# A change to a kernel

A Trainium2 kernel in raw Bass. Each change is traced through the code before it is run; then its result is given, and at the end why.

## The inputs

From the reference program:

~~~python
kernel_name = 'mk_metaformer_d2_conv_nchw128_r4_ab1854'
~~~

The reference program's inputs, by name, type and shape:

~~~text
x: float32 [2, 32, 64, 64]
L0_conv_e0b0c1: float32 [32, 32, 3, 3]
L0_conv_e0b0c2: float32 [32, 32, 3, 3]
L0_conv_e0b1c1: float32 [32, 32, 3, 3]
L0_conv_e0b1c2: float32 [32, 32, 3, 3]
L0_conv_e1b0c1: float32 [32, 32, 3, 3]
L0_conv_e1b0c2: float32 [32, 32, 3, 3]
L0_conv_e1b0ds: float32 [32, 32, 1, 1]
L0_conv_e1b1c1: float32 [32, 32, 3, 3]
L0_conv_e1b1c2: float32 [32, 32, 3, 3]
L0_conv_e2b0c1: float32 [32, 32, 3, 3]
L0_conv_e2b0c2: float32 [32, 32, 3, 3]
L0_conv_e2b0ds: float32 [32, 32, 1, 1]
L0_conv_e2b1c1: float32 [32, 32, 3, 3]
L0_conv_e2b1c2: float32 [32, 32, 3, 3]
L0_conv_dec0w: float32 [32, 32, 2, 2]
L0_conv_dec1w: float32 [32, 32, 2, 2]
L0_ffn_gate_w: float32 [16, 32]
L0_ffn_gate_b: float32 [16]
L0_ffn_weight1: float32 [16, 33, 128]
L0_ffn_weight2: float32 [16, 129, 32]
L1_conv_Wv: float32 [32, 32]
L1_conv_bv: float32 [32]
L1_conv_Wom: float32 [32, 108]
L1_conv_bom: float32 [108]
L1_conv_Wo: float32 [32, 32]
L1_conv_gamma: float32 [32]
L1_conv_beta: float32 [32]
L1_conv_Wc: float32 [32, 32]
L1_ffn_gate_w: float32 [16, 32]
L1_ffn_gate_b: float32 [16]
L1_ffn_weight1: float32 [16, 33, 128]
L1_ffn_weight2: float32 [16, 129, 32]
~~~

## The kernel

This version passes the check below. Parts that the changes do not touch are left out, as marked.

~~~python
import itertools
from contextlib import ExitStack
import numpy as np
import concourse.bass as bass
from concourse import mybir
F32 = mybir.dt.float32
I32 = mybir.dt.int32
ALU = mybir.AluOpType
ACT = mybir.ActivationFunctionType
AX_X = mybir.AxisListType.X
NI, C, HW = 2, 32, 64
R = 4
NY = HW // R
COLS = NI * NY * HW
BANK = 512
NQ = COLS // BANK
EXP, TOPK, HID = 16, 8, 128
# ... lines 18 to 20 left out
G, K, CG = 4, 9, 8
SHIFT0 = -65
NSHIFT = 130
SPAN = 8
MAX_SPANS = (NSHIFT + SPAN - 1) // SPAN
MAX_PAIRS = NSHIFT // 2 + 1
# ... lines 27 to 29 left out
SLOTS = K + 1
TAPS = K * HW
VROWS = HW + SPAN - 1
VN = VROWS * CG
PY = TOP_SHIFT + VROWS
PX = TOP_SHIFT + 6 + 1 + HW
PROW = PY * CG
# ... lines 37 to 42 stand in the diff
S1 = ["e0b0c1", "e0b0c2", "e0b1c1", "e0b1c2", "e1b0c2", "e1b1c1", "e1b1c2", "e2b0c2", "e2b1c1", "e2b1c2"]
S2 = ["e1b0c1", "e2b0c1"]
DS = ["e1b0ds", "e2b0ds"]
# ... lines 46 to 49 left out
    at, out = 0, {}
# ... lines 51 to 61 left out
def constants():
# ... lines 63 to 88 left out
    steps = SHIFT0 + np.arange(NSTEPS)
    low = np.where(steps > SHIFT0, steps, FAR)
    put("steps", np.tile(np.concatenate([low, steps]), (128, 1)))
    put("shift", np.tile(-(SHIFT0 + np.arange(NSHIFT + 14)), (128, 1)))
    put("unit", np.stack([2 * p + 1, 2 * p], axis=1))
    put("span", np.tile(SPAN * np.arange(MAX_SPANS), (128, 1)))
# ... lines 95 to 113 stand in the diff
        def sb(name, shape, dt=F32):
            return ctx.enter_context(nc.sbuf_tensor(name, shape, dt))
        def sem(name):
            return ctx.enter_context(nc.semaphore(name))
        planes = nc.dram_tensor("planes", [NI * G * PLANE], F32, kind="Internal").ap()
        X = sb("X", [128, COLS])
        cst = sb("cst", [128, NCST])
        Wo_bd = sb("Wo_bd", [128, 128])
        Wc_bd = sb("Wc_bd", [128, 128])
# ... lines 123 to 129 stand in the diff
        ranges = sb("ranges", [1, 4 * G], I32)
        counts = sb("counts", [1, G], I32)
        arena = sb("arena", [128, 47300])
        def area(at, n):
            return arena[:, at:at + n]
# ... lines 135 to 137 left out
        ident = const("ident")
# ... lines 139 to 153 left out
        SQ = area(21248, COLS)
        U = area(23296, COLS)
# ... lines 156 to 176 left out
        OM = area(0, 108 * HW).rearrange("p (j y) -> p j y", y=HW)
        VAL4 = area(6912, 2048).rearrange("p (g y c) -> p g y c", g=G, c=CG)
        SMP = area(6912, 2048)
        HY = SPAN * SLOTS * HW
        hy = area(8960, 2 * HY)
        PAD = 0
        ax = area(19200, 4 * SLOTS * HW).rearrange("p (b j t) -> p b j t", b=2, j=2)
        hys = [area(8960 + at, 2 * HY) for at in (HW, 0)]
        axs = [area(19200 + at, 4 * SLOTS * HW).rearrange("p (b j t) -> p b j t", b=2, j=2) for at in (HW, 0)]
# ... lines 186 to 197 left out
        unit_taps = area(46292, G * MAX_SPANS)
# ... lines 199 to 209 left out
        row_ends = area(44100, 72).rearrange("p (h a k) -> p h a k", h=2, k=K)
        ends = area(44172, 8).rearrange("p (h g) -> p h g", h=2)
        zero_bank = area(44200, BANK)
        own_shift = area(46640, SPAN + 4)
# ... lines 214 to 219 stand in the diff
        T1 = ctx.enter_context(nc.psum_tensor("T1", [128, BANK], F32))
        x_in, ln_cst_in, cst_in, raw_in, small_in = [sem("x_in0"), sem("x_in1")], sem("ln_cst_in"), sem("cst_in"), sem("raw_in"), sem("small_in")
        ffn_in = sem("ffn_in")
# ... lines 223 to 227 left out
        ln_std, ln_rstd, ln_out = sem("ln_std"), sem("ln_rstd"), sem("ln_out")
# ... lines 229 to 245 left out
        d_seen, d_tr, d_spread, d_bc, d_rng, d_cmp = (sem("d_seen"), sem("d_tr"), sem("d_spread"), sem("d_bc"),
                                                      sem("d_rng"), sem("d_cmp"))
        d_cols, d_words, words_read = sem("d_cols"), sem("d_words"), sem("words_read")
        pads_zero, z_bank = sem("pads_zero"), sem("z_bank")
        hat_abs, hat_y, hy_ready, ax_ready, first_hats, own_shifts = (
            sem("hat_abs"), sem("hat_y"), sem("hy_ready"), sem("ax_ready"), sem("first_hats"), sem("own_shifts"))
        v_loaded = [sem("v_loaded0"), sem("v_loaded1")]
# ... lines 253 to 259 stand in the diff
        d_std, d_sc, d_bn, d_zs, d_wc = sem("d_std"), sem("d_sc"), sem("d_bn"), sem("d_zs"), sem("d_wc")
        stored = sem("stored")
        def bank(t, q):
            return t[:, q * BANK:(q + 1) * BANK]
# ... lines 264 to 267 left out
        def windows(t, n, y0, ny, step=1, dx=0, w=None):
# ... lines 269 to 295 left out
        raw_up = raw[:, RAW3 + 64:RAWN].rearrange("p (v l m) -> p v l m", v=2, l=2)
        W_ALL = 5 * 2 + 2 + 2 + 2 * R
        block = ctx.enter_context(nc.Block())
# ... lines 299 to 305 stand in the diff
            return psA[:, 1024 * b:1024 * b + 1024].rearrange("p (n s y) -> p n s y", n=NI, s=SPAN)
        def acc_bank(g):
            return ln_bank(g)[:, 0:BANK]
        def offsets(axis, g):
            return OM[:, (axis * G + g) * K:(axis * G + g + 1) * K, :].rearrange("p k y -> p (k y)")
        def hold(eng, value, lo, hi, reg=None, at_least=None, at_most=None):
            reg = reg or eng.alloc_register(f"held{next(held)}")
            if at_most is None and at_least is None:
                eng.reg_mov(reg, value)
                return eng.snap(reg, min_val=lo, max_val=hi)
            raw_value = scratch_of(eng)
            eng.reg_mov(raw_value, value)
            if at_most is not None:
                eng.reg_alu(reg if at_least is None else raw_value, eng.snap(raw_value), at_most, op=ALU.min)
            if at_least is not None:
                eng.reg_alu(reg, eng.snap(raw_value), at_least, op=ALU.max)
            return eng.snap(reg, min_val=lo, max_val=hi)
# ... lines 323 to 328 left out
        def registers(eng, *names):
            regs = {}
            for name in names:
                regs[name] = eng.alloc_register(name)
                eng.reg_mov(regs[name], 0)
            return regs
        def group_start(eng, g):
            found = []
            for i in (0, 2):
                reg = eng.alloc_register(f"start{next(held)}")
# ... lines 339 to 341 left out
        def group_counts(eng, g):
            reg = eng.alloc_register(f"counts{next(held)}")
# ... lines 344 to 349 left out
        def unit_word(eng, regs, at, name="word"):
            return load(eng, regs[name], words, at)
        def row_pairs(eng, word, reg):
            return hold(eng, word >> 16 & 15, 1, SPAN // 2, reg=reg)
        def tap_pairs(eng, word, reg):
            return hold(eng, word >> 12 & 15, 1, 5, reg=reg)
        def next_column(eng, regs, here, ic, nc):
            more = hold(eng, ic + 1 < nc, 0, 1, reg=regs["more"])
            rest = hold(eng, nc * -1 + MAX_SPANS, 0, MAX_SPANS - 1, reg=regs["rest"])
            return hold(eng, here + 1 + rest - more * rest, 0, G * MAX_SPANS, reg=regs["after"])
        UNIT = G * MAX_SPANS
        def following(eng, regs, g, ic, nc, own, after):
            more = hold(eng, ic + 1 < nc, 0, 1, reg=regs["more"]) if g < G - 1 else None
# ... lines 363 to 368 left out
        def load_ffn(sp, f):
# ... lines 370 to 377 left out
            sp.dma_start(gb, bass.AP(gate_b.tensor, f * EXP, [[0, 8], [1, EXP], [1, 1]])).then_inc(ffn_in, 16)
# ... lines 379 to 381 left out
        def dcn_sync(sp, l, regs):
# ... lines 383 to 386 left out
            else:
                for b in range(2):
                    sp.wait_ge(v_loaded[b], hold(sp, sp.snap(regs["units"]) * 16, 0, 1 << 20))
                    sp.sem_inc(sp_turn, 1)
# ... lines 391 to 401 left out
            def weighed(g, ip, ic):
# ... lines 403 to 405 left out
                sp.wait_ge(m_ready, sp.snap(regs["steps"]))
# ... lines 407 to 411 left out
            sp.dma_start(words.rearrange("p (i w) -> p i w", w=UNIT), unit_words[0:MAX_PAIRS, :]).then_inc(d_words, 16)
            group += [group_start(sp, g) for g in range(1, G)]
            sp.wait_ge(d_words, 16 * (l + 1))
            for g in range(G):
                xlo, ylo = group[g]
                after = group[g + 1] if g < G - 1 else None
# ... lines 418 to 429 left out
            sp.sem_inc(words_read, 1)
        @block.sync
        def _(sp):
            sp.dma_start(cst[:, 0:FIRST_CONST], consts[:, 0:FIRST_CONST]).then_inc(ln_cst_in, 16)
            for n in range(NI):
                for r in range(R):
                    src = bass.AP(x.tensor, n * C * HW * HW + r * HW, [[HW * HW, C], [R * HW, NY], [1, HW]])
                    sp.dma_start(X[32 * r:32 * r + 32, n * 1024:(n + 1) * 1024].rearrange(
                        "p (y x) -> p y x", x=HW), src).then_inc(x_in[n], 16)
# ... lines 439 to 446 left out
            sp.dma_start(tap_lut[:, :], tap_table).then_inc(small_in, 16)
            sp.dma_start(vecs[:, 0:1], bass.AP(gamma.tensor, 0, [[0, R], [1, C], [1, 1]])).then_inc(small_in, 16)
            sp.dma_start(vecs[:, 1:2], bass.AP(beta.tensor, 0, [[0, R], [1, C], [1, 1]])).then_inc(small_in, 16)
# ... lines 450 to 454 left out
            for q in range(NQ):
                sp.wait_ge(x_upd, 3 * NQ + q + 1)
                n, half = divmod(q, 2)
                for r in range(R):
                    dst = bass.AP(out.tensor, n * C * HW * HW + half * 8 * R * HW + r * HW,
                                  [[HW * HW, C], [R * HW, 8], [1, HW]])
                    sp.dma_start(dst, bank(X, q)[32 * r:32 * r + 32, :].rearrange("p (y x) -> p y x", x=HW))\
                        .then_inc(stored, 16)
# ... lines 463 to 495 stand in the diff
            pool.memset(area(7616, 896), 0.0).then_inc(w_zero, 1)
            pool.memset(Dw, 0.0).then_inc(w_zero, 1)
# ... lines 498 to 500 left out
            def scaled_copy(dst, src, by):
                if made[0]:
                    pool.wait_ge(w_ready, made[0])
                pool.tensor_scalar(dst, src, by, None, ALU.mult).then_inc(w_ready, 1)
# ... lines 505 to 523 left out
            pool.memset(zeros, 0.0).then_inc(zeroed, 1)
# ... lines 525 to 543 left out
        def banded_dve(dve):
            dve.wait_ge(w_zero, 1)
            dve.wait_ge(raw_in, 16 * R)
            for one in BANDS[1]:
                dst, src = band(1, *one)
                dve.tensor_scalar(dst, src, BN_S, None, ALU.mult).then_inc(t_ready, 1)
        def ln_bank(q):
            return [psW[:, 0], psW[:, 1], T0, T1][q]
        def ln_pe(pe, i, src, ready):
# ... lines 553 to 556 left out
            for q in range(NQ):
                pe.wait_ge(ln_sq, NQ * i + q + 1)
                for m in range(4 * q, 4 * q + 4):
                    mm = pe.matmul(ln_bank(q)[:, 4 * (m % 4):4 * (m % 4) + 4], SQ[:, 128 * m:128 * m + 128], const("chan_mean4"),
                                   start=True, stop=True, skip_group_check=True)
                mm.then_inc(ln_var, 1)
            for q in range(NQ):
                pe.wait_ge(ln_spread, NQ * i + q + 1)
                for m in range(4 * q, 4 * q + 4):
                    mm = pe.transpose(psA[:, 128 * m:128 * m + 128], SQ[:, 128 * m:128 * m + 128], ident)
                mm.then_inc(ln_wide, 1)
# ... lines 568 to 575 left out
        def ln_dve(dve, i, src, ready, dst, after=None):
# ... lines 577 to 597 left out
        def unet_pe(pe):
            pe.wait_ge(t_ready, 2 * R)
            pe.wait_ge(borders, 4 * (len(A) + len(B) + len(D)))
            def pair(ps, weights, moving, **flags):
                for h in range(2):
                    mm = pe.matmul(ps[64 * h:64 * h + 64], weights[h], moving[h], skip_group_check=True,
                                   tile_position=(0, 64 * h), **flags)
                return mm
            for j, (i, n, y0, ny) in enumerate(CHUNKS):
# ... lines 607 to 616 left out
                if name in S1:
                    v = S1.index(name)
                    for k in range(3):
                        mm = pair(ps, (T3[:, 0, v, k, :], T3[:, 1, v, k, :]), windows(src, n, y0, ny, 1, k),
                                  start=k == 0, stop=False)
                    if res is not None:
                        mm = pair(ps, (ident[:, 0:64], ident[:, 64:128]), windows(res, n, y0, ny, 1, 1),
                                  start=False, stop=True)
                    if ds_src is not None:
# ... lines 626 to 628 left out
                        mm = pair(ps, (w, w), x, start=False, stop=True)
                else:
                    pe.wait_ge(w_ready, W_ALL)
                    v = S2.index(name)
                    for b in range(2):
                        for k in range(3):
                            w = S3[:, b, v, k, :]
                            x = [windows(src, n, 2 * y0 + h, ny, 2, k, size)[b] for h in range(2)]
                            mm = pair(ps, (w, w), x, start=b == 0 and k == 0, stop=b == 1 and k == 2)
# ... lines 638 to 740 left out
        OB = FX[:, 396:460].rearrange("p (h o) -> p h o", h=2)
# ... lines 742 to 841 left out
        def ffn_dve(dve, f):
# ... lines 843 to 895 left out
            dve.tensor_tensor(own_pool, T1[:, 0:64].rearrange("p (j c) -> p j c", j=2),
                              const("parity").rearrange("p (j c) -> p j c", c=1).broadcast_to([128, 2, C]),
                              ALU.mult).then_inc(f_own, 1)
            dve.wait_ge(f_own, f + 1)
            dve.tensor_reduce(own_sum, own_pool.rearrange("p j c -> p c j"), AX_X, ALU.add).then_inc(f_sum, 1)
            dve.wait_ge(f_sum, f + 1)
            dve.wait_ge(f_rden, f + 1)
            dve.tensor_scalar(own_rep, own_sum.rearrange("p (a c) -> p a c", a=1).broadcast_to([128, 4, C]), rden, None,
                              ALU.mult).then_inc(f_rep, 1)
            dve.wait_ge(f_spread, f + 1)
            dve.tensor_tensor(pool_bd,
                              T0[:, 0:32].rearrange("p (a n e) -> p a n e", a=1, n=NI).broadcast_to([128, 4, NI, EXP]),
                              own[:, 8:72].rearrange("p (a n e) -> p a n e", a=4, n=1).broadcast_to(
                                  [128, 4, NI, EXP]), ALU.mult).then_inc(f_bd, 1)
            dve.wait_ge(f_h, f + 1)
            dve.tensor_tensor(hid_in, T1[0:32, 0:HID], W1b, ALU.add).then_inc(f_hb, 1)
# ... lines 912 to 920 left out
            for q in range(NQ):
                dve.wait_ge(f_y, NQ * f + q + 1)
                dve.tensor_tensor(bank(X, q), bank(X, q), bank(psA, q), ALU.add).then_inc(x_upd, 1)
# ... lines 924 to 929 left out
        def dcn_pe(pe, l, regs):
# ... lines 931 to 933 left out
            for i, (y0, ny) in enumerate(OM_GROUPS):
                q = 3 if i == 0 else 4
                if l == 0:
                    pe.wait_ge(ln_out, 2 * NQ + q)
# ... lines 938 to 942 left out
                for r in range(R):
                    rows = slice(32 * r, 32 * r + 32)
                    pe.matmul(om_bank(i, r)[:, 0:140 * ny], const("ones")[rows],
                              biases[rows, 0:ny, :].rearrange("p t j -> p (t j)"), start=True, stop=False,
                              skip_group_check=True, tile_position=(32 * r, 0))
                for t in range(ny):
                    for r in range(R):
                        rows = slice(32 * r, 32 * r + 32)
                        mm = pe.matmul(om_bank(i, r)[:, 140 * t:140 * t + 140], src[rows, 2 * HW * (y0 + t):2 * HW * (y0 + t + 1)], Wcat[rows, :],
                                       start=False, stop=t == ny - 1, skip_group_check=True, tile_position=(32 * r, 0))
                mm.then_inc(d_om, 1)
            pe.wait_ge(d_seen, 2 * (l + 1))
            for h in range(2):
                mm = pe.transpose(ln_bank(0)[0:72, 128 * h:128 * h + 128], seen[:, 72 * h:72 * h + 72], ident)
            mm.then_inc(d_tr, 1)
            def rest(bank_):
# ... lines 959 to 964 left out
            pe.matmul(ln_bank(1)[:, 0:144], const("ones", 72), spread_in.rearrange("p h j -> p (h j)"), start=True, stop=True,
                      skip_group_check=True).then_inc(d_bc, 1)
            clear(acc_bank(0))
            pe.wait_ge(d_cols, l + 1)
            clear(acc_bank(1))
            clear(acc_bank(2))
# ... lines 971 to 976 stand in the diff
            def sums(b, next_at):
                word = pe.snap(regs["word"], min_val=0, max_val=(1 << 23) - 1)
                row_pairs(pe, word, regs[f"rows{b}"])
                pairs = tap_pairs(pe, word, regs["pairs"])
                for n in range(NI):
                    at = 1024 * b + BANK * n
                    pe.matmul(psA[:, at:at + BANK], no_weight, no_value, start=True, stop=True,
                              skip_group_check=True)
                with pe.Fori(0, pairs):
                    for i, h in itertools.product(range(2), range(2)):
                        pe.wait_ge(p_ready, pe.snap(regs["taps"]) + (2 * i + h + 1))
                        pe.sem_inc(pe_turn, 1)
                        for n in range(NI):
                            rows = slice(64 * n, 64 * n + 64)
                            at = 1024 * b + BANK * n
                            mm = pe.matmul(psA[64 * h:64 * h + 64, at:at + BANK], ident[rows, rows], Pt[rows, i, h], start=False,
                                           stop=True, skip_group_check=True, tile_position=(64 * n, 64 * h))
                        mm.then_inc(w_sum, 1)
# ... lines 995 to 1000 stand in the diff
                        pe.wait_ge(m_ready, pe.snap(regs["steps"]) + (2 * i + h + 1))
                        pe.matmul(acc_bank(g)[64 * h:64 * h + 64], const("stack"), Mt[:, i, h], start=False, stop=True,
                                  skip_group_check=True, tile_position=(0, 64 * h)).then_inc(acc_sum, 1)
                    pe.reg_add(regs["steps"], regs["steps"], 4)
            unit_word(pe, regs, 0)
            for g in range(G):
                m, nc_ = group_counts(pe, g)
                with pe.Fori(0, nc_) as ic:
# ... lines 1009 to 1021 stand in the diff
                mm = pe.transpose(psA[:, 128 * b:128 * b + 128], SMP[:, 128 * b:128 * b + 128], ident)
                if b % 4 == 3:
                    mm.then_inc(d_turn, 1)
            pe.wait_ge(d_val, NQ * (l + 1))
            for q in range(NQ):
                pe.matmul(bank(psA, q), Wo_bd[:, :], bank(VAL, q), start=True, stop=True).then_inc(d_wo, 1)
# ... lines 1028 to 1033 left out
            if l == 1:
                for q in range(NQ):
                    pe.wait_ge(d_zs, q + 1)
                    pe.matmul(bank(psA, q), Wc_bd[:, :], bank(Zt, q), start=True, stop=True).then_inc(d_wc, 1)
        def val_out(k):
            return (VAL.rearrange("p (n b x) -> p b n x", n=NI, b=NY)[:, 4 * k:4 * k + 4],
                    bank(psA, k).rearrange("p (b n x) -> p b n x", b=4, n=NI))
        def smp_out(g):
            return (SMP.rearrange("p (y g c) -> p g y c", g=G, c=CG)[:, g],
# ... lines 1043 to 1049 stand in the diff
                    for dst, src in om_out(i, r):
                        act.activation(dst, src, ACT.Copy).then_inc(d_act, 1)
            planes_of = OM.rearrange("p j y -> p (j y)")
# ... lines 1053 to 1056 left out
            def hats(dst, src, column, done):
# ... lines 1058 to 1061 left out
                act.wait_ge(hat_abs, act.snap(regs["abses"]))
                if done is not ax_ready:
                    act.sem_inc(act_turn, 1)
                act.activation(dst, dst, ACT.Relu, bias=1.0, scale=-1.0).then_inc(done, 1)
            def pair_hats(b, g, column):
                hats(ax[:, b, :, HW:HW + TAPS], planes_of[:, bass.ds(g * TAPS, TAPS)], column, ax_ready)
            def row_hats(to, g, column, s0, n, done):
                dst = hy[:, bass.ds(to + s0 * (SLOTS * HW), n * SLOTS * HW)].rearrange("p (s t) -> p s t", s=n)
# ... lines 1070 to 1078 stand in the diff
            for k in range(4):
                row_hats(to, 0, own_at(2 * k), 2 * k, 2, first_hats)
            for b in range(2):
                pair_hats(b, 0, own_at(SPAN + 2 * b))
# ... lines 1083 to 1085 left out
            for g in range(G):
                xlo, ylo = group[g]
                after = group[g + 1] if g < G - 1 else None
# ... lines 1089 to 1094 stand in the diff
                        row_hats(to, ng, shift_at(ny + SPAN // 2 * half), SPAN // 2 * half, SPAN // 2, hat_y)
                    with act.Fori(1, m) as i:
                        for b in range(2):
                            x = hold(act, xlo + i * 4 + 2 * b, 0, TOP_SHIFT + 6, reg=regs["x"], at_most=TOP_SHIFT + 6)
# ... lines 1099 to 1103 left out
            act.wait_ge(acc_sum, act.snap(regs["steps"]) + LEAD)
# ... lines 1105 to 1123 left out
        def dcn_dve(dve, l, regs):
            if l == 0:
                dve.wait_ge(small_in, 16 * (4 * R + 3))
                rs = const("rowsel")
                for w, i in ((Wo_bd, 0), (Wc_bd, 1)):
                    dve.tensor_tensor(w[:, :].rearrange("p (r c) -> p r c", r=R),
                                      wraw[:, i, :].rearrange("p (r c) -> p r c", r=1).broadcast_to([128, R, C]),
                                      rs.rearrange("p (r c) -> p r c", c=1).broadcast_to([128, R, C]),
                                      ALU.mult).then_inc(bd_ready, 1)
                hy_pad = hy.rearrange("p (s k y) -> p s k y", k=SLOTS, y=HW)[:, :, PAD, :]
                ax_pad = ax.rearrange("p b j (k y) -> p (b j) k y", k=SLOTS)[:, :, PAD, :]
                dve.wait_ge(ln_out, 3 * NQ)
# ... lines 1136 to 1138 left out
                dve.sem_inc(hy_ready, 1)
            else:
                dve.wait_ge(hy_ready, dve.snap(regs["due"]) + 1)
                dve.sem_inc(dve_turn, 1)
                dve.wait_ge(ax_ready, dve.snap(regs["hats"]))
                dve.sem_inc(dve_turn, 1)
                for b in range(2):
                    dve.wait_ge(v_loaded[b], dve.snap(regs["loads"]))
                    dve.sem_inc(dve_turn, 1)
# ... lines 1148 to 1153 left out
            def step(ins):
                ins.then_inc(d_cmp, 1)
                own[0] += 1
            def settle():
                dve.wait_ge(d_cmp, OWN_STEPS * l + own[0])
# ... lines 1159 to 1167 left out
                step(dve.tensor_scalar(step_cmp[:, h], const("steps", 72)[:, NSTEPS * h:NSTEPS * (h + 1)],
                                       extreme[0:72, h:h + 1], None, ALU.is_le))
# ... lines 1170 to 1226 left out
            first, last, height, count = [unit_rows[:, h] for h in range(4)]
            step(dve.tensor_scalar(first, first, 200.0, 0.0, ALU.add, ALU.max))
            step(dve.tensor_scalar(last, last, float(SPAN), 0.0, ALU.min, ALU.max))
# ... lines 1230 to 1237 stand in the diff
            for v in (5.0, 7.0):
                step(dve.scalar_tensor_tensor(out=count, in0=height, scalar=v, in1=count, op0=ALU.is_ge, op1=ALU.add))
                settle()
            step(dve.tensor_scalar(last, count, -2.0, float(SPAN), ALU.mult, ALU.add))
# ... lines 1242 to 1245 left out
            dve.scalar_tensor_tensor(out=unit_words, in0=first, scalar=1048576.0, in1=unit_taps, op0=ALU.mult,
                                     op1=ALU.add).then_inc(d_cols, 1)
# ... lines 1248 to 1259 left out
            masks = OM.rearrange("p j y -> p (j y)")[:, 2 * G * TAPS:2 * G * TAPS + TAPS]
            to = dve.snap(regs["rows_at"], min_val=0, max_val=HY)
# ... lines 1262 to 1278 left out
            def weights(b, rows_at, beside=None, at=None):
                first_tap(b)
                dve.reg_add(regs["hats"], regs["hats"], 1)
                dve.wait_ge(ax_ready, dve.snap(regs["hats"]))
                dve.sem_inc(dve_turn, 1)
                with dve.Fori(0, held_in(f"pairs{b}", 5, 1)):
                    for i, h in itertools.product(range(2), range(2)):
                        if h == 0:
                            slot = held_in("second", 16 * K) * (HW // 16) if i else held_in("first", K - 1) * HW
                        along_y = hys[i][:, bass.ds(rows_at, HY)].rearrange("p (s t) -> p s t", s=SPAN)[:, :, bass.ds(slot, HW)]
                        along_x = axs[i][:, b, h:h + 1, bass.ds(slot, HW)]
                        dve.tensor_tensor(Pt[:, i, h].rearrange("p (s y) -> p s y", s=SPAN), along_y,
                                          along_x.broadcast_to([128, SPAN, HW]), ALU.mult)\
                            .wait_op(w_sum, regs["slots"], "sem-ge").then_inc(p_ready, 1)
# ... lines 1293 to 1298 left out
                        elif (i, h) == (1, 0):
                            dve.reg_alu(regs[f"list{b}"], regs[f"list{b}"], 8, op=ALU.logical_shift_right)
                            first_tap(b)
                        dve.reg_add(regs["slots"], regs["slots"], 1)
            def weigh(b):
# ... lines 1304 to 1310 stand in the diff
                    s = held_in("step", SPAN - 2)
                    for i, h in itertools.product(range(2), range(2)):
                        w = psA[:, bass.ds((s + i) * HW + (1024 * b + BANK * h), HW)]
                        v = Vt[:, b, h, bass.ds((s + i) * CG, HW * CG)]
                        dve.tensor_tensor(Mt[:, i, h].rearrange("p (y c) -> p y c", c=CG), v.rearrange("p (y c) -> p y c", c=CG),
                                          w.rearrange("p (y c) -> p y c", c=1).broadcast_to([128, HW, CG]), ALU.mult)\
                            .wait_op(acc_sum, regs["steps"], "sem-ge").then_inc(m_ready, 1)
# ... lines 1318 to 1326 left out
            for g in range(G):
                m, nc_ = chunks[g]
                with dve.Fori(0, nc_) as ic:
                    here = dve.snap(regs["here"], min_val=0, max_val=G * MAX_SPANS - 1)
                    rows_at = dve.snap(regs["rows_at"], min_val=0, max_val=HY)
# ... lines 1332 to 1334 left out
                    dve.wait_ge(hy_ready, dve.snap(regs["due"]) + 1)
                    dve.sem_inc(dve_turn, 1)
                    weights(0, rows_at, columns)
                    after = dve.snap(regs["after"], min_val=0, max_val=G * MAX_SPANS)
                    with dve.Fori(1, m):
# ... lines 1340 to 1344 left out
                        dve.reg_add(regs["at"], regs["at"], UNIT)
                    weights(1, rows_at, at=after)
                    weigh(0)
                    unit_word(dve, regs, after + UNIT, "coming")
# ... lines 1349 to 1355 stand in the diff
            for g in range(0, G, 2):
                dst, src = smp_out(g)
                dve.tensor_copy(dst, src).then_inc(d_smp, 1)
# ... lines 1359 to 1363 left out
            for q in range(NQ):
                dve.wait_ge(d_wo, NQ * l + q + 1)
                dve.bn_stats(stats[:, q, :], bank(psA, q)).then_inc(d_st, 1)
# ... lines 1367 to 1371 left out
            dve.tensor_tensor(small[:, 12:13], small[:, 12:13], small[:, 12:13], ALU.mult).then_inc(d_dev, 1)
            dve.wait_ge(d_dev, 3 * l + 2)
            dve.wait_ge(d_agg, l + 1)
            dve.tensor_tensor(small[:, 10:11], small[:, 12:13], small[:, 9:10], ALU.add).then_inc(d_dev, 1)
# ... lines 1376 to 1378 left out
            dve.tensor_tensor(small[:, 13:14], small[:, 13:14], vecs[:, 0:1], ALU.mult).then_inc(d_sc, 1)
            dve.wait_ge(d_sc, 4 * l + 2)
            dve.tensor_tensor(small[:, 15:16], T0[:, 0:1], small[:, 13:14], ALU.mult).then_inc(d_sc, 1)
            dve.wait_ge(d_sc, 4 * l + 3)
            dve.tensor_tensor(small[:, 14:15], vecs[:, 1:2], small[:, 15:16], ALU.subtract).then_inc(d_sc, 1)
            if l == 1:
                for q in range(NQ):
                    dve.wait_ge(d_bn, NQ + q + 1)
                    dve.tensor_tensor(rows_of(Zt, q), rows_of(Zt, q), block_rows(SHT, q), ALU.add).then_inc(d_zs, 1)
                for q in range(NQ):
                    dve.wait_ge(d_wc, q + 1)
                    dve.tensor_tensor(bank(X, q), bank(X, q), bank(psA, q), ALU.add).then_inc(x_upd, 1)
        LN_FOR = [(0, x_loaded, "eps6"), (1, x_updated(0), "eps5"), (2, x_updated(1), "eps6"),
                  (3, x_updated(2), "eps5")]
# ... lines 1393 to 1399 stand in the diff
            ln_pe(pe, 1, X, x_updated(0))
            ffn_pe(pe, 0)
# ... lines 1402 to 1404 left out
            ln_pe(pe, 3, X, x_updated(2))
            ffn_pe(pe, 1)
# ... lines 1407 to 1413 stand in the diff
            act.wait_ge(cst_in, 16)
            ln_act(act, 1, "eps5")
# ... lines 1416 to 1420 left out
            ffn_act(act, 1)
        @block.vector
# ... lines 1423 to 1429 stand in the diff
                dve.memset(top[:, :, 0:nb, 0:w:w - 1], 0.0).then_inc(borders, 1)
                dve.memset(bot[:, :, 0:nb, 0:w:w - 1], 0.0).then_inc(borders, 1)
# ... lines 1432 to 1446 left out
def prepare(inputs):
# ... lines 1448 to 1451 left out
    ds = np.stack([a("L0_conv_" + n)[:, :, 0, 0] for n in DS]).transpose(2, 0, 1).reshape(C, 64)
# ... lines 1453 to 1455 left out
    def planes(t):
        n = t.shape[0]
        off = t[:, :, 0:18].reshape(n, G, 3, 3, 2).transpose(0, 4, 1, 3, 2)
        mask = t[:, :, 18:27].reshape(n, 1, G, 3, 3).transpose(0, 1, 2, 4, 3)
        return np.concatenate([off, mask], axis=1).reshape(n, 108)
# ... lines 1461 to 1492 left out
~~~

## The check

Each version is built for the chip and then run in the instruction-level simulator with its race detector on. The run must end, and the outputs must be finite and agree with the reference within bounds. A version can fail by a data race, a semaphore race, a deadlock, NaN or inf, wrong values, a read of memory that it has not written, or a refusal by the build. The simulator fills memory that was never written with NaN and refuses most reads of bytes that still belong to an earlier tile.

## Change 1, to the kernel above

~~~diff
--- before.py
+++ after.py
@@ -37,6 +37,7 @@
 PLANE = PX * PROW
 NSTEPS = NSHIFT - 1
 LEAD = 4
+SHARES = 2
 ZERO_REPEATS = 16
 ZERO = NI * G * PLANE // (128 * ZERO_REPEATS)
 BN_S = float(1.0 / np.sqrt(1.0 + 0.001))
@@ -95,19 +96,20 @@
     put("bit", np.tile(2 ** np.arange(K) + 2048, (128, 1)))
     return t
 def tap_lists():
-    t = np.zeros(1 << K, np.int64)
+    t = np.zeros((2, 1 << K), np.int64)
     for mask in range(1 << K):
-        taps = [k for k in range(K) if mask >> k & 1]
-        if len(taps) == K:
-            taps = taps[1:]
-        taps = taps[::-1]
+        taps = [k for k in range(K) if mask >> k & 1][::-1]
+        shared = 0 if len(taps) < 3 else 2 - len(taps) % 2
+        for i, k in enumerate(taps[:shared]):
+            t[1, mask] |= k + 1 << 4 * i
+        taps = taps[shared:]
         for i in range(0, len(taps), 2):
             a, b = taps[i], taps[i + 1] if i + 1 < len(taps) else K
-            t[mask] |= (a | (b + 1) % (K + 1) << 4) << 4 * i
+            t[0, mask] |= (a | (b + 1) % (K + 1) << 4) << 4 * i
         if not taps:
-            t[mask] = K
+            t[0, mask] = K
     assert 0 <= t.min() and t.max() < 1 << 31
-    return t.astype(np.int32).reshape(1, 1 << K)
+    return t.astype(np.int32).reshape(1, 2 << K)
 def metaformer_kernel(nc, x, convw, gate_w, gate_b, w1, w2, w2b, wcat, wo, gamma, beta,
                       wct, consts, tap_table, bias_rows, out):
     with ExitStack() as ctx:
@@ -123,7 +125,7 @@
         Wcat = sb("Wcat", [128, 140])
         biases = sb("biases", [128, 3, 140])
         wraw = sb("wraw", [128, 2, C])
-        tap_lut = sb("tap_lut", [1, 1 << K], I32)
+        tap_lut = sb("tap_lut", [1, 2 << K], I32)
         vecs = sb("vecs", [128, 2])
         stats = sb("stats", [128, 4, 6])
         small = sb("small", [128, 16])
@@ -214,6 +216,11 @@
         zero_half = zero_bank.bitcast(mybir.dt.bfloat16)
         no_value, no_weight = zero_half[:, 0:BANK], zero_half[:, BANK:BANK + 128]
         zeros = area(28112, ZERO)
+        Pp = [area(at, 2048).rearrange("p (i h t) -> p i h t", i=2, h=2) for at in (38776, 31300)]
+        SPARE = 33350
+        spare_rows = area(SPARE, 2 * SLOTS * HW)
+        hats_from = area(8960, SPARE + 2 * SLOTS * HW - 8960)
+        fewer = area(46660, G * MAX_SPANS)
         psA = ctx.enter_context(nc.psum_tensor("psA", [128, COLS], F32))
         psW = ctx.enter_context(nc.psum_tensor("psW", [128, 2, BANK], F32))
         T0 = ctx.enter_context(nc.psum_tensor("T0", [128, BANK], F32))
@@ -253,7 +260,7 @@
         p_ready, w_sum, m_ready, acc_sum, pe_turn = (sem("p_ready"), sem("w_sum"),
                                                                sem("m_ready"), sem("acc_sum"), sem("pe_turn"))
         act_turn, dve_turn, sp_turn = sem("act_turn"), sem("dve_turn"), sem("sp_turn")
-        rows_begun, pool_turn = sem("rows_begun"), sem("pool_turn")
+        pool_turn, q_ready, pool_sum, spare_zero = sem("pool_turn"), sem("q_ready"), sem("pool_sum"), sem("spare_zero")
         d_smp, d_turn, d_val, d_wo, d_st, d_agg, d_mean, d_dev, d_varm = (
             sem("d_smp"), sem("d_turn"), sem("d_val"), sem("d_wo"), sem("d_st"), sem("d_agg"), sem("d_mean"), sem("d_dev"),
             sem("d_varm"))
@@ -299,7 +306,7 @@
         OM_GROUPS = [(0, 3), (3, 3), (6, 3), (9, 3), (12, 3), (15, 1)]
         NOM = len(OM_GROUPS)
         OM_ACT = OM_DVE = 4 * NOM
-        OWN_STEPS = 40
+        OWN_STEPS = 42
         def om_bank(i, r):
             return ln_bank(r) if i % 2 == 0 else bank(psA, r)
         def w_bank(b):
@@ -463,33 +470,90 @@
             sp.wait_ge(stored, 16 * R * NQ)
         def dcn_pool(pool, l, regs):
             planes_of = OM.rearrange("p j y -> p (j y)")
+            ROW = SLOTS * HW
+            if l == 0:
+                pool.wait_ge(ln_out, 3 * NQ)
+                for unused in (spare_rows, area(38776, 2048), area(31300, 2048)):
+                    pool.memset(unused, 0.0).then_inc(spare_zero, 1)
+                pool.wait_ge(spare_zero, 3)
             pool.wait_ge(d_words, 16 * (l + 1))
+            pool.wait_ge(d_cmp, OWN_STEPS * (l + 1))
+            def share(b, rows_at, at):
+                word = unit_word(pool, regs, at)
+                pool.reg_alu(regs["taken"], regs["word"], 511, op=ALU.bitwise_and)
+                pool.reg_load(regs["list"], tap_lut[0:1, bass.ds(pool.snap(regs["taken"], min_val=0, max_val=511) + (1 << K), 1)])
+                taps = pool.snap(regs["list"], min_val=0, max_val=255)
+                row = hold(pool, word >> 20 & 7, 0, SPAN - 2, reg=regs["row"])
+                rows = row_pairs(pool, word, regs["rows"])
+                pool.reg_mov(regs["from"], row * ROW + rows_at)
+                pool.reg_mov(regs["to"], row * HW)
+                slots = [hold(pool, (taps & 15) * HW, 0, K * HW, reg=regs["first"]),
+                         hold(pool, (taps >> 4) * HW, 0, K * HW, reg=regs["second"])]
+                pool.reg_add(regs["units"], regs["units"], 1)
+                pool.wait_ge(pool_sum, pool.snap(regs["units"]))
+                pool.sem_inc(pool_turn, 1)
+                pool.reg_add(regs["hats"], regs["hats"], 1)
+                pool.wait_ge(ax_ready, pool.snap(regs["hats"]))
+                pool.sem_inc(pool_turn, 1)
+                with pool.Fori(0, rows):
+                    source = pool.snap(regs["from"], min_val=0, max_val=2 * HY - 2 * ROW)
+                    target = pool.snap(regs["to"], min_val=0, max_val=(SPAN - 2) * HW)
+                    for i, slot in enumerate(slots):
+                        along_y = hys[1][:, bass.ds(source, 2 * ROW)].rearrange("p (h s t) -> p h s t", h=1, s=2)[:, :, :, bass.ds(slot, HW)]
+                        along_x = axs[1][:, b, :, bass.ds(slot, HW)].rearrange("p h (s t) -> p h s t", s=1)
+                        pool.tensor_tensor(Pp[b][:, i, :, bass.ds(target, 2 * HW)].rearrange("p h (s t) -> p h s t", s=2),
+                                           along_y.broadcast_to([128, 2, 2, HW]), along_x.broadcast_to([128, 2, 2, HW]), ALU.mult)\
+                            .then_inc(q_ready, 1)
+                    pool.reg_add(regs["from"], regs["from"], 2 * ROW)
+                    pool.reg_add(regs["to"], regs["to"], 2 * HW)
             for g in range(G):
                 m, nc_ = group_counts(pool, g)
                 with pool.Fori(0, nc_) as ic:
-                    to = hold(pool, (pool.snap(regs["spans"]) + 1 & 1) * HY, 0, HY)
+                    here = hold(pool, ic + g * MAX_SPANS, 0, G * MAX_SPANS - 1, reg=regs["here"])
+                    spans = pool.snap(regs["spans"])
+                    rows_at = hold(pool, (spans & 1) * HY, 0, HY, reg=regs["rows_at"])
                     if g < G - 1:
                         more = hold(pool, ic + 1 < nc_, 0, 1, reg=regs["more"])
                         ng = hold(pool, more * -1 + (g + 1), g, g + 1, reg=regs["next_g"])
                     else:
                         ng = g
                     mask = planes_of[:, bass.ds((ng + 2 * G) * TAPS, TAPS)].rearrange("p (s t) -> p s t", s=1)
-                    begun = pool.snap(regs["units"])
-                    for k in range(4):
-                        first = hold(pool, m * 2 + (k - 4), 1, 2 * MAX_PAIRS, reg=regs["turns"], at_least=min(k + 1, 3))
-                        pool.wait_ge(rows_begun, begun + first)
+                    pool.reg_mov(regs["pair"], 0)
+                    def masks():
+                        k = pool.snap(regs["pair"], min_val=0, max_val=4)
+                        spare = hold(pool, k >> 2, 0, 1, reg=regs["spare"])
+                        at = hold(pool, rows_at * -1 + HY, 0, HY, reg=regs["mask_at"])
+                        at = hold(pool, at + k * (2 * ROW) + spare * (at * -1 + (SPARE - 8960 - HY)), 0, SPARE - 8960, reg=regs["mask_at"])
+                        pool.reg_alu(regs["due"], k, 1, op=ALU.logical_shift_right)
+                        pool.reg_alu(regs["due"], regs["due"], 1, op=ALU.min)
+                        pool.wait_ge(hat_y, spans * 2 + pool.snap(regs["due"], min_val=0, max_val=1) + 1)
                         pool.sem_inc(pool_turn, 1)
-                        if k % 2 == 0:
-                            pool.wait_ge(hat_y, pool.snap(regs["spans"]) * 2 + (1 + k // 2))
-                            pool.sem_inc(pool_turn, 1)
-                        for s in range(2 * k, 2 * k + 2):
-                            h = hy[:, bass.ds(to + s * (SLOTS * HW), SLOTS * HW)].rearrange("p (s t) -> p s t", s=1)[:, :, HW:HW + TAPS]
+                        pool.wait_ge(hy_ready, pool.snap(regs["masks"]))
+                        pool.sem_inc(pool_turn, 1)
+                        for s in range(2):
+                            h = hats_from[:, bass.ds(at + s * ROW, ROW)].rearrange("p (s t) -> p s t", s=1)[:, :, HW:HW + TAPS]
                             pool.tensor_tensor(h, h, mask, ALU.mult).then_inc(hy_ready, 1)
-                    pool.reg_add(regs["units"], begun, m * 2)
+                        pool.reg_add(regs["masks"], regs["masks"], 2)
+                        pool.reg_alu(regs["pair"], regs["pair"], 1, op=ALU.add)
+                        pool.reg_alu(regs["pair"], regs["pair"], 4, op=ALU.min)
+                    pool.wait_ge(hy_ready, pool.snap(regs["masks"]))
+                    pool.sem_inc(pool_turn, 1)
+                    share(0, rows_at, here)
+                    with pool.Fori(1, m) as i:
+                        share(1, rows_at, i * 2 * UNIT + (here - UNIT))
+                        masks()
+                        share(0, rows_at, i * 2 * UNIT + here)
+                        masks()
+                    share(1, rows_at, m * 2 * UNIT + (here - UNIT))
+                    masks()
+                    masks()
                     pool.reg_add(regs["spans"], regs["spans"], 1)
+            pool.reg_add(regs["hats"], regs["hats"], 2)
         @block.gpsimd
         def _(pool):
-            regs = registers(pool, "units", "spans", "more", "next_g", "turns")
+            regs = registers(pool, "units", "hats", "masks", "spans", "more", "next_g", "here", "rows_at", "word", "taken", "list", "row", "rows",
+                             "from", "to", "first", "second", "pair", "spare", "mask_at", "due")
+            pool.reg_mov(regs["masks"], 1)
             for r in range(R):
                 pool.dma_start(raw[32 * r:32 * r + 32, :], convw).then_inc(raw_in, 16)
             pool.memset(Tw, 0.0).then_inc(w_zero, 1)
@@ -971,6 +1035,7 @@
             for n in range(12):
                 rest(acc_bank(2))
             if l == 0:
+                pe.sem_inc(pool_sum, SHARES)
                 pe.sem_inc(w_sum, LEAD)
                 pe.sem_inc(acc_sum, LEAD)
             pe.wait_ge(d_words, 16 * (l + 1))
@@ -995,6 +1060,16 @@
                         if (i, h) == (0, 1):
                             unit_word(pe, regs, next_at)
                     pe.reg_add(regs["taps"], regs["taps"], 4)
+            def shared(b):
+                pe.reg_add(regs["shares"], regs["shares"], pe.snap(regs[f"rows{b}"], min_val=1, max_val=SPAN // 2) * 2)
+                pe.wait_ge(q_ready, pe.snap(regs["shares"]))
+                pe.sem_inc(pe_turn, 1)
+                for i, h, n in itertools.product(range(2), range(2), range(NI)):
+                    rows = slice(64 * n, 64 * n + 64)
+                    at = 1024 * b + BANK * n
+                    mm = pe.matmul(psA[64 * h:64 * h + 64, at:at + BANK], ident[rows, rows], Pp[b][rows, i, h], start=False,
+                                   stop=True, skip_group_check=True, tile_position=(64 * n, 64 * h))
+                mm.then_inc(pool_sum, 1)
             def accumulate(g, b):
                 with pe.Fori(0, pe.snap(regs[f"rows{b}"], min_val=1, max_val=SPAN // 2)):
                     for i, h in itertools.product(range(2), range(2)):
@@ -1009,13 +1084,17 @@
                     here = ic + g * MAX_SPANS
                     after = next_column(pe, regs, here, ic, nc_)
                     sums(0, here + UNIT)
+                    shared(0)
                     with pe.Fori(1, m) as i:
                         sums(1, i * 2 * UNIT + here)
                         accumulate(g, 0)
+                        shared(1)
                         sums(0, i * 2 * UNIT + UNIT + here)
                         accumulate(g, 1)
+                        shared(0)
                     sums(1, after)
                     accumulate(g, 0)
+                    shared(1)
                     accumulate(g, 1)
             pe.wait_ge(d_smp, NQ * (l + 1))
             for b in range(NY):
@@ -1043,7 +1122,7 @@
                     acc_bank(g).rearrange("p (y c) -> p y c", c=CG))
         def dcn_act(act, l, regs):
             if l > 0:
-                act.wait_ge(hy_ready, hold(act, act.snap(regs["spans"]) * SPAN + 1, 1, 1 << 12))
+                act.wait_ge(hy_ready, hold(act, act.snap(regs["masks"]) + 1, 1, 1 << 12))
             for i in range(NOM):
                 act.wait_ge(d_om, NOM * l + i + 1)
                 for r in (0, 1):
@@ -1070,9 +1149,13 @@
                 hats(dst[:, :, HW:HW + TAPS], planes_of[:, bass.ds(g * TAPS + G * TAPS, TAPS)], column, done)
             def multiplied(g, ip, ic):
                 word = unit_word(act, regs, ip * UNIT + (ic + g * MAX_SPANS))
-                act.reg_add(regs["steps"], regs["steps"], row_pairs(act, word, regs["rows"]) * 4)
+                rows = row_pairs(act, word, regs["rows"])
+                act.reg_add(regs["steps"], regs["steps"], rows * 4)
+                act.reg_add(regs["shares"], regs["shares"], rows * 2)
                 act.reg_add(regs["taps"], regs["taps"], tap_pairs(act, word, regs["rows"]) * 4)
                 act.wait_ge(p_ready, act.snap(regs["taps"]))
+                act.sem_inc(act_turn, 1)
+                act.wait_ge(q_ready, act.snap(regs["shares"]))
                 act.sem_inc(act_turn, 1)
             to = hold(act, (act.snap(regs["spans"]) & 1) * HY, 0, HY)
             act.wait_ge(own_shifts, 2 * (l + 1))
@@ -1089,6 +1172,7 @@
                 m, nc_ = group_counts(act, g)
                 with act.Fori(0, nc_) as ic:
                     act.reg_add(regs["spans"], regs["spans"], 1)
+                    act.reg_add(regs["masks"], regs["masks"], m * 4)
                     to = hold(act, (act.snap(regs["spans"]) & 1) * HY, 0, HY)
                     ng, nx, ny, _ = following(act, regs, g, ic, nc_, (xlo, ylo), after)
                     for half in range(2):
@@ -1230,8 +1314,10 @@
             step(dve.tensor_scalar(unit_taps, unit_taps, 2048.0, 4096.0, ALU.add, ALU.max))
             settle()
             step(dve.tensor_scalar(first, first, float(SPAN - 1), None, ALU.min))
+            step(dve.tensor_scalar(fewer, unit_taps, 8192.0, -4096.0, ALU.is_ge, ALU.mult))
             settle()
             step(dve.tensor_tensor(height, last, first, ALU.subtract))
+            step(dve.tensor_tensor(unit_taps, unit_taps, fewer, ALU.add))
             settle()
             step(dve.tensor_scalar(count, height, 3.0, 1.0, ALU.is_ge, ALU.add))
             settle()
@@ -1304,7 +1390,9 @@
                 dve.reg_alu(regs["taken"], regs[f"word{b}"], 16, op=ALU.logical_shift_right)
                 dve.reg_alu(regs["bound"], regs["taken"], 15, op=ALU.bitwise_and)
                 dve.reg_alu(regs["step"], regs[f"word{b}"], 20, op=ALU.logical_shift_right)
-                dve.sem_inc(rows_begun, 1)
+                dve.reg_add(regs["weighed"], regs["weighed"], 1)
+                dve.wait_ge(pool_sum, dve.snap(regs["weighed"]) + SHARES)
+                dve.sem_inc(dve_turn, 1)
                 dve.wait_ge(v_loaded[b], dve.snap(regs["loads"]) + (32 - 16 * b))
                 dve.reg_add(regs["loads"], regs["loads"], 16)
                 with dve.Fori(0, held_in("bound", SPAN // 2, 1)):
@@ -1349,7 +1437,7 @@
                     weigh(1)
                     dve.reg_mov(regs["here"], after)
                     dve.reg_mov(regs["rows_at"], rows_at * -1 + HY)
-                    dve.reg_add(regs["due"], regs["due"], SPAN)
+                    dve.reg_add(regs["due"], regs["due"], m * 4)
             dve.reg_add(regs["hats"], regs["hats"], 2)
             dve.reg_add(regs["loads"], regs["loads"], 32)
             dve.wait_ge(acc_sum, dve.snap(regs["steps"]) + (LEAD - 1))
@@ -1393,7 +1481,7 @@
         @block.tensor
         def _(pe):
             pe.wait_ge(ln_cst_in, 16)
-            regs = registers(pe, "taps", "steps", "word", "pairs", "rows0", "rows1", "more", "rest", "after")
+            regs = registers(pe, "taps", "shares", "steps", "word", "pairs", "rows0", "rows1", "more", "rest", "after")
             ln_pe(pe, 0, X, x_loaded)
             unet_pe(pe)
             pe.wait_ge(cst_in, 16)
@@ -1407,7 +1495,7 @@
         @block.scalar
         def _(act):
             act.wait_ge(ln_cst_in, 16)
-            regs = registers(act, "abses", "taps", "steps", "spans", "word", "rows", "more", "next_g", "next_x", "next_y", "x")
+            regs = registers(act, "abses", "masks", "shares", "taps", "steps", "spans", "word", "rows", "more", "next_g", "next_x", "next_y", "x")
             banded_act(act)
             ln_act(act, 0, "eps6")
             unet_act(act)
@@ -1423,7 +1511,7 @@
         def _(dve):
             dve.memset(biases[:, :, :], 0.0).then_inc(biases_zero, 1)
             dve.wait_ge(ln_cst_in, 16)
-            regs = registers(dve, "slots", "steps", "hats", "due", "rows_at", "here", "at", "rest", "loads", "word0", "word1", "list0", "list1", "pairs0",
+            regs = registers(dve, "slots", "weighed", "steps", "hats", "due", "rows_at", "here", "at", "rest", "loads", "word0", "word1", "list0", "list1", "pairs0",
                              "pairs1", "first", "second", "taken", "coming", "step", "bound", "more", "after", "next_g")
             for top, bot in A + B + D:
                 nb, w = top.shape[2], top.shape[3]
~~~

### Trace

**1. The diff, hunk by hunk.**
- `SHARES = 2` is new.
- `tap_lists` gets two rows. Row 1 holds up to two shared taps, row 0 the rest.
- `tap_lut` grows to `2 << K` = 1024 int32.
- New arena views: `Pp` at 38776 and 31300 (2048 each), `spare_rows` at 33350 (1280), `hats_from`, and `fewer` at 46660 (68).
- Semaphores: `rows_begun` goes; `q_ready`, `pool_sum` and `spare_zero` come.
- `OWN_STEPS` goes from 40 to 42.
- `dcn_pool` computes `Pp` in `share` and masks two rows per call in `masks`.
- PE gains `shared(b)`, adding `Pp[b]` into the psA banks of b.
- ACT counts `masks` and `shares` and waits on `q_ready`.
- DVE gains two steps, a `pool_sum` wait in `weigh`, and `due` grows by 4m per span.

**2. Are the tap lists consistent with the pair count?** The word carries 2048 per tap plus 2048, and bits 12..15 are the pairs.
- Two taps: 6144 plus a mask of at most 511 is below 8192, so one pair is kept and `shared` is 0.
- Three taps: 8192 or more, so 2 pairs become 1. One tap is shared and two remain.
- Four taps: 2 become 1, with two shared and two left.
- Nine taps: 5 become 4, with one shared and eight left.
- Zero taps: 4096 gives one pair, with entry K.

The top byte with nine taps is the pair (1, 0), so b + 1 = 1 sits at bit 28, below 2^31. With eight taps only three pairs remain. The assertion holds, and every tap is counted exactly once.

**3. Are the DVE steps ordered?** `fewer` reads `unit_taps` after the `settle()` that follows the max. `unit_taps += fewer` comes after another `settle()`, and a third follows. That is two extra `step` calls, and 40 + 2 = 42. `fewer` covers 46660..46728. `own_shift` ends at 46652 and `unit_taps` at 46360. Some views are left out, so only these printed neighbours can be compared.

**4. Does Pool read the right hats?** Row hats fill slots 1..9 from base 8960. `hys[1]` and `axs[1]` are the views at offset 0, and row 1 stores k + 1. Slot and tap therefore agree, and an absent tap gives slot 0, the pad, whose product is zero.

Bounds: row ≤ 6 and rows_at ≤ 5120 give 3840 + 5120 = 8960, and with 1280 more that is exactly 10240. The target is at most 384 + 128 = 512. All operands are SBUF with three free dimensions of 2, 2, 64, and no PSUM operand appears. The Trainium skill's PSUM page bars GpSimd from PSUM, and this code respects that.

**5. Is `Pp` initialised and protected?** Pool memsets both buffers and the spare rows in layer 0, then waits `spare_zero` ≥ 3. PE streams all 512 columns, including rows that a unit did not write. Those columns are finite, and `weigh` reads only the rows from `step` through its pairs, the same start and count that `share` uses.

Reuse: unit 1 waits `pool_sum` ≥ 1 and unit 2 waits ≥ 2, both met by `sem_inc(pool_sum, SHARES)`. Unit 3 waits ≥ 3, so `shared` of unit 1, the last user of `Pp[0]`, has finished. The b order on Pool is 0, (1, 0)..., 1, the same as on PE, so alternation continues across spans.

**6. Does `q_ready` match?** A unit with 3 row pairs gives 3 × 2 = 6 increments. PE adds `rows_b * 2` = 6, and ACT adds `rows * 2` before `tap_pairs` overwrites that register. On PE, `rows1` is set by `sums(1)` and still belongs to the same unit at `shared(1)`. Likewise, `rows0` is rewritten only after `accumulate(g, 0)`.

**7. Can DVE and PE meet in a psA bank?** `weigh` for unit n waits `pool_sum` ≥ n + 2, which is `shared` of unit n. By the Trainium skill's TensorE page, matmuls complete in program order, so the sums of that unit are also done. During `weigh(0)`, PE writes the banks of b = 1 or the acc banks. The next `sums(0)` follows `accumulate(g, 0)`, which waits for every product. In `shared`, row tile n goes to bank offset 512n, so different row tiles never share a bank. Column tiles h use separate partitions. The flags accumulate onto a bank that `sums` opened with `start=True`. No collision arises.

**8. Can the four engines lock?**
- DVE issues weights(u) and then weigh(u−1), which needs shared(u−1). PE issues that before sums(u).
- Pool share(u) needs shared(u−2) and the ax hats of u.
- ACT replaces the ax hats after `p_ready` and `q_ready` of the unit that used them. Neither depends on the replacement.
- In weights(u), products beyond the first four need PE to reach sums(u). PE gets there after accumulate and shared of earlier units, whose DVE and Pool parts are issued earlier.

The chain always points backwards.

**9. Do the masks cover eight rows?** Calls per span are 2(m − 1) + 2 = 2m.
- m = 2: pairs 0, 1, 2, 3, eight rows.
- m = 5: ten calls, pairs 0..3 and then six at k = 4. There, `at` is SPARE − 8960 = 24390, and 24390 + 1280 = 25670 is the length of `hats_from`.
- `MIN_TURNS` keeps m ≥ 2.

Each call raises `hy_ready` by 2, hence 4m per span, equal to DVE `due` and ACT `masks`. The `hat_y` waits are spans·2 + 1 for k = 0, 1 and + 2 for k ≥ 2, matching one increment per half.

**10. Is the first span masked before `share`?** No `hy_ready` beyond 1 is awaited there. Pool does wait `d_cmp` ≥ 42(l + 1). The lines in which DVE masks the first rows are left out, so whether they count as steps cannot be seen. The same wait orders the pads and `tap_lut`, since DVE passed `small_in` and the pads earlier.

**11. WAR on hy, OM and words.** ACT rewrites a hy buffer at the next span's start, after `multiplied` has waited `q_ready` for its readers. OM is rewritten in layer 1 after ACT and DVE wait on the full `hy_ready`. Pool's word loads precede its `q_ready`, which PE and then DVE consume before the next words are made. Spare rows are touched in place, each call waiting for the previous `hy_ready`. At the end of layer 1, trailing masks on the spare rows have no printed later wait. Which FFN view lies there is left out.

**12. Space.** `tap_lut` adds 2 KiB per partition. `NCST` is not shown, so no total can be formed.

**13. Weighing.** Counts, slots, bounds and bank order close on the printed lines. What remains are left-out arena views and the first-row masks. The riskiest new access is Pool reading hats while ACT later replaces them, closed by `act.wait_ge(q_ready, act.snap(regs["shares"]))`. The forecast is a pass; a data race is the likeliest alternative.

Verdict before the run: it passes the check (chance of passing: 75 in 100).

### Result

The version passed the check. It also gave the right result on a Trainium2 chip.

## Why change 1 passed

A near version read memory that it had not written, or went out of bounds:

~~~text
RuntimeError: Attempt to read data for sbuf tensor arena (id: 19) accessed memory that's partially uninitialized
~~~

From that version to this one:

~~~diff
--- before.py
+++ after.py
@@ -472,9 +472,11 @@
             planes_of = OM.rearrange("p j y -> p (j y)")
             ROW = SLOTS * HW
+            if l == 0:
+                pool.wait_ge(ln_out, 3 * NQ)
+                for unused in (spare_rows, area(38776, 2048), area(31300, 2048)):
+                    pool.memset(unused, 0.0).then_inc(spare_zero, 1)
+                pool.wait_ge(spare_zero, 3)
             pool.wait_ge(d_words, 16 * (l + 1))
             pool.wait_ge(d_cmp, OWN_STEPS * (l + 1))
-            if l == 0:
-                pool.memset(spare_rows, 0.0).then_inc(spare_zero, 1)
-                pool.wait_ge(spare_zero, 1)
             def share(b, rows_at, at):
                 word = unit_word(pool, regs, at)
~~~

The easiest break is the partial writing of `Pp`. For each row pair `share` writes two of the eight 64-column rows in each of the four `i`, `h` quarters. `rows` runs from 1 to `SPAN // 2`, so a unit with one pair fills 128 of 512 columns.

`shared(b)` nevertheless gives PE all of `Pp[b][rows, i, h]`, 512 columns. The extra columns need only be written and finite, because `weigh` reads just the unit's own rows.

The line that keeps it right is `for unused in (spare_rows, area(38776, 2048), area(31300, 2048)):` with its memset. The two areas are exactly `Pp[0]` and `Pp[1]`. `pool.wait_ge(spare_zero, 3)` puts the fills before Pool's first product, and PE's `q_ready` wait follows those products.

The near version cleared only `spare_rows` and waited for 1. Its message names `arena` as "partially uninitialized". The message names no instruction; the reader is likely a `shared` matmul over a short unit. The rule, that most reads of never-written memory are refused, comes from the check and the message.

The trace in hindsight. Step 5 decided it: it saw that PE streams columns a unit did not write, and named the memset of both buffers. Step 13 ranked the hat replacement as riskiest; the near run shows that the unwritten columns were the place that did break.

Recounted and right: the pairs for 2, 3, 4, 8 and 9 taps, 42 steps, 8960 + 1280 = 10240, 24390 + 1280 = 25670, and 4m per span.

Step 10 rested on left-out first-mask lines. Steps 3, 11 and 12 left arena neighbours, the later FFN view and the space total open. The passing run shows that it builds and that no fault was met there on these inputs; the chip result was right too. Other inputs were not run.

To carry over. When a new buffer is filled only over part of its width per unit but its consumer reads the full width, check that every column is written, in each of its copies, before the first full read. Discarding the extra results later does not make the read legal in the simulator.
